# Two causal attentions, routed expert layers and a selective scan

A Trainium2 kernel in raw Bass, and a series of changes to it. Each change is traced through the code, then its result is given.

The kernel runs a chain of phases, each with its own on-chip buffers, its own semaphores and one block of per-engine instruction streams; results pass between phases through DRAM scratch tensors. `attention_phase` walks 32 groups with four `qs`/`ks`/`vs` slots: the tensor engine scores group g + 2 for its row maxima while it weighs group g, the Scalar engine applies `Exp`, and the Vector engine reduces maxima and evacuates `pO`. `experts_phase` moves row tiles through transpose, up projection, activation, second transpose and down projection with mostly two-slot buffers. Within a phase every cross-engine edge is a semaphore count, with initial credits standing for free buffers. When a phase ends, `Semaphores.__exit__` clears and frees its semaphores, except those named `sent` and `gathered`, and then issues an all-engine barrier.

## The inputs

The reference program's inputs, by name, type and shape:

~~~text
L0_attn_x: float32 [4, 1024, 256]
L0_attn_w_qkv: float32 [768, 256]
L0_attn_w_out: float32 [256, 256]
L0_ffn_norm1_w: float32 [256]
L0_ffn_norm2_w: float32 [256]
L0_ffn_Wq: float32 [256, 256]
L0_ffn_Wdkv: float32 [128, 256]
L0_ffn_Wuk: float32 [256, 128]
L0_ffn_Wuv: float32 [256, 128]
L0_ffn_Wo: float32 [256, 256]
L0_ffn_ln_g: float32 [128]
L0_ffn_ln_b: float32 [128]
L0_ffn_gate_w: float32 [4, 256]
L0_ffn_gate_b: float32 [4]
L0_ffn_W1: float32 [4, 1024, 256]
L0_ffn_b1: float32 [4, 1024]
L0_ffn_W2: float32 [4, 256, 1024]
L0_ffn_b2: float32 [4, 256]
L1_attn_A_log: float32 [256, 16]
L1_attn_W_x: float32 [96, 256]
L1_attn_W_dt: float32 [256, 64]
L1_attn_b_dt: float32 [256]
L1_attn_D_param: float32 [256]
L1_ffn_gate_w: float32 [8, 256]
L1_ffn_gate_b: float32 [8]
L1_ffn_w1: float32 [8, 256, 1024]
L1_ffn_b1: float32 [8, 1024]
L1_ffn_w2: float32 [8, 1024, 256]
L1_ffn_b2: float32 [8, 256]
~~~

## The kernel

This version passes the check below. Parts that the changes do not touch are left out, as marked.

~~~python
import math
from contextlib import ExitStack
import numpy as np
import concourse.bass as bass
from concourse import mybir
F32 = mybir.dt.float32
BF16 = mybir.dt.bfloat16
I32 = mybir.dt.int32
U32 = mybir.dt.uint32
ALU = mybir.AluOpType
ACT = mybir.ActivationFunctionType
AX = mybir.AxisListType
P = 128
BATCH, SEQ, D = 4, 1024, 256
TOK = BATCH * SEQ
H, HD = 16, 16
KC = D // P
BLK = 512
SUB = BLK // P
HPG = 4
HG = H // HPG
GROUPS = 2 * BATCH * HG
NQT = SEQ // P
TILES = TOK // P
E0, K0 = 4, 1
E1, K1 = 8, 2
PARTS = 3
SPLIT = [(0, 0), (0, 1), (1, 0), (1, 1), (0, 2), (2, 0)]
SROWS = len(SPLIT) * HD
MROWS = 2
VW = 2 * HD
MASKED = -1.0e30
LN_EPS, RMS_EPS = 1e-5, 1e-6
# ... lines 34 to 36 left out
class Semaphores:
    GPSIMD_DMAS = ("sent", "gathered")
    def __init__(self, nc, prefix):
        self.nc, self.prefix, self.held = nc, prefix, []
    def __call__(self, name):
        s = self.nc.alloc_semaphore(self.prefix + name)
        if name not in self.GPSIMD_DMAS:
            self.held.append(s)
        return s
    def __enter__(self):
        return self
    def __exit__(self, *_):
        self.nc.clear_and_free_semaphores(self.held)
        self.nc.all_engine_barrier()
class Steps:
    def __init__(self, eng, sem, turn=0, per_turn=0):
        self.eng, self.sem, self.turn, self.per_turn, self.n = eng, sem, turn, per_turn, 0
    def __call__(self, ins):
        ins.then_inc(self.sem, 1)
        self.n += 1
        self.eng.wait_ge(self.sem, self.turn * self.per_turn + self.n)
    def end(self):
        assert self.n == self.per_turn, (self.n, self.per_turn)
def project_phase(nc, T):
    with ExitStack() as ctx:
        sb = lambda n, s, d=F32: ctx.enter_context(nc.sbuf_tensor("pj_" + n, s, d))
        ps = lambda n, s, d=F32: ctx.enter_context(nc.psum_tensor("pj_" + n, s, d))
# ... lines 64 to 110 left out
        NCONST = 11
        PAIRS = 8
        @block.sync
        def _(sp):
            for dst, src in ((ident, "ident"), (cos, "cos"), (sin, "sin"), (w_qk, "w_qk"), (w_v, "w_v"),
                             (m_q, "m_q"), (m_dkv, "m_dkv"), (m_k, "m_k"), (m_v, "m_v"), (norm1, "norm1"),
                             (lng, "lng")):
                sp.dma_start(dst[:], T[src]).then_inc(consts, 16)
            for h in range(2):
                sp.dma_start(x[:, h], T["x"][0, :, SUB * h:SUB * h + SUB, :]).then_inc(x_in[h], 16)
            def turn(b, last):
                for h in range(2):
                    n = 2 * b + h
                    sp.wait_ge(normed, n + 1)
                    if not last:
                        sp.dma_start(x[:, h], T["x"][b + 1, :, SUB * h:SUB * h + SUB, :]).then_inc(x_in[h], 16)
                    sp.dma_start(T["xn"][b, :, SUB * h:SUB * h + SUB, :], xn[:, h]).then_inc(xn_stored[h], 16)
                    for s in range(PAIRS):
                        k, p = PAIRS * n + s, s % 2
                        at, qk, c = s // 4, s // 2 % 2, s % 2
                        sp.wait_ge(lo_done, k + 1)
                        for g2 in range(2):
                            sp.dma_start(
                                T["qk_parts"][at * BATCH + b, 2 * c + g2, qk].rearrange("a r t -> r a t")[
                                    :, :, BLK * h:BLK * h + BLK],
                                parts[64 * g2:64 * g2 + 64, p]).then_inc(stored[p], 16)
                        if s not in (3, 6):
                            continue
                        at = s // 6
                        sp.wait_ge(v_ev, 4 * n + 2 * at + 3)
                        for hg in range(HG):
                            sp.dma_start(
                                T["v_pad"][at * BATCH + b, hg, BLK * h:BLK * h + BLK, :].rearrange(
                                    "(j p) w -> p j w", p=P),
                                val[:, at, :, P * hg:P * hg + P]).then_inc(v_stored[at], 16)
# ... lines 146 to 250 left out
                    def values(at, half):
                        act.wait_ge(v_mm, 4 * n + 2 * at + half + 1)
                        if half == 0:
                            act.wait_ge(v_stored[at], 64 * (n + 1))
                        for j in range(2):
                            ins = a.activation(
                                val[:, at, 2 * half + j].rearrange("p (h w) -> p h w", w=VW)[:, :, 0:HD],
                                pV[:, half, D * j:D * j + D].rearrange("p (h w) -> p h w", w=HD), ACT.Copy)
                        ins.then_inc(v_ev, 1)
# ... lines 260 to 270 left out
        def _(pool):
            g = nc.gpsimd
            with pool.Fori(0, BATCH) as b:
                for h in range(2):
                    n = 2 * b + h
                    for s in range(PAIRS):
                        k, p = PAIRS * n + s, s % 2
                        pool.wait_ge(pair_rot, k + 3)
                        g.tensor_tensor(rot[:, p], tc[:, p], ts[:, p], ALU.add).then_inc(rotd, 1)
                        pool.wait_ge(hi_done, k + 1)
                        g.tensor_tensor(rest[:, p], rot[:, p], parts[:, p, 0], ALU.subtract).then_inc(rest_done, 1)
                        pool.wait_ge(mid_done, k + 1)
                        g.tensor_tensor(parts[:, p, 2], rest[:, p], parts[:, p, 1],
                                        ALU.subtract).then_inc(lo_done, 1)
        @block.tensor
        def _(pe):
# ... lines 287 to 289 left out
            with pe.Fori(0, BATCH) as b:
                for h in range(2):
# ... lines 292 to 310 left out
                    def pair(s):
# ... lines 312 to 322 left out
                        ins.then_inc(pair_mm, 1)
                    def values(at, half):
                        if half == 0 and at == 0:
                            pe.wait_ge(lat_ev, n + 1)
                        else:
                            pe.wait_ge(v_ev, 4 * n + 2 * at + half)
                        for j in range(2):
                            jj = 2 * half + j
                            if at == 0:
                                for kc in range(KC):
                                    ins = t.matmul(pV[:, half, D * j:D * j + D],
                                                   xnT[:, h, kc, P * jj:P * jj + P], w_v[:, kc],
                                                   start=kc == 0, stop=kc == KC - 1)
                            else:
                                ins = t.matmul(pV[:, half, D * j:D * j + D], latT[:, P * jj:P * jj + P],
                                               m_v[:], start=True, stop=True)
                        ins.then_inc(v_mm, 1)
# ... lines 340 to 350 left out
def attention_phase(nc, T):
    with ExitStack() as ctx:
        sb = lambda n, s, d=F32: ctx.enter_context(nc.sbuf_tensor("at_" + n, s, d))
        ps = lambda n, s, d=F32: ctx.enter_context(nc.psum_tensor("at_" + n, s, d))
        sem = ctx.enter_context(Semaphores(nc, "at_"))
        NBUF = 4
        AHEAD = 2
        masks_in = sb("masks_in", [P, 3, P])
        masks = sb("masks", [P, 3, P], BF16)
        ident, mask_q, mask_k = masks[:, 0], masks[:, 1], masks[:, 2]
        qs = sb("qs", [SROWS + MROWS, NBUF, HPG, SEQ], BF16)
        ks = sb("ks", [SROWS + MROWS, NBUF, HPG, SEQ], BF16)
        vs = sb("vs", [P, NBUF, NQT, HPG * VW])
        mp = sb("mp", [P, 2, HPG * NQT])
        mx = sb("mx", [P, HPG * NQT])
        mm = sb("mm", [P, MROWS, HPG * NQT], BF16)
# ... lines 367 to 377 left out
            "s_mm", "s_red", "mm_ready", "mt_ready", "m_out"))
        w_mm, exp_done, pv_mm, dve, out_ready = (sem(n) for n in ("w_mm", "exp", "pv_mm", "dve", "out_ready"))
        zeroed, cleared = sem("zeroed"), sem("cleared")
        out_stored = [sem("out_stored0"), sem("out_stored1")]
        block = ctx.enter_context(nc.Block())
        PIECES = [(h, qt, c) for h in range(HPG) for qt in range(NQT) for c in range((qt + 4) // 4)]
        SPREAD = 1.15
        COLUMNS = HPG * (2 * P * NQT * (NQT + 1) // 2 + P * NQT)
        NP = len(PIECES) + 2
        NW = NQT * HPG
        LOADS = 2 * len(SPLIT) + 1
        TURNS = GROUPS // NBUF
        def groups(eng, body):
            with eng.Fori(0, TURNS - 1) as i:
                for u in range(NBUF):
                    body(NBUF * i + u, u, i, False)
            for u in range(NBUF):
                body(NBUF * (TURNS - 1) + u, u, TURNS - 1, True)
        @block.sync
        def _(sp):
            sp.dma_start(masks_in[:], T["masks"]).then_inc(consts, 16)
            parts = T["qk_parts"].rearrange("a g q p r t -> (a g) q p r t")
            vals = T["v_pad"].rearrange("a g t w -> (a g) t w")
            def load(g, u):
                for n, which in enumerate(SPLIT):
                    for side, dst in enumerate((qs, ks)):
                        sp.dma_start(dst[HD * n:HD * n + HD, u],
# ... lines 405 to 425 left out
            for u in range(AHEAD):
                send_maxima(u, u)
            def body(g, u, i, last):
                if not last or u + NBUF - 1 < NBUF:
                    sp.wait_ge(pv_mm, NQT * g + 2)
                    load(g + NBUF - 1, (u + NBUF - 1) % NBUF)
                if not last or u + AHEAD < NBUF:
# ... lines 433 to 439 left out
        def _(dve_e):
            v = nc.vector
            for credit, count in ((exp_done, 2), (pv_mm, 2), (out_stored[0], 16),
                                  (out_stored[1], 16), (s_red, 2), (out_ready, 1), (m_out, 16)):
                v.sem_inc(credit, count)
            v.memset(zero[:], 0.0).then_inc(zeroed, 1)
            v.memset(ks[SROWS:SROWS + MROWS], 1.0).then_inc(ones, 1)
            v.memset(mp[:], -3.0e38).then_inc(ones, 1)
            dve_e.wait_ge(ones, 2)
            dve_e.wait_ge(consts, 16)
            v.tensor_copy(masks[:], masks_in[:]).then_inc(ones, 1)
            def maxima(g):
                for n, (h, qt, c) in enumerate(PIECES):
                    width = min(BLK, P * (qt + 1) - BLK * c)
                    dve_e.wait_ge(s_mm, NP * g + n + 1)
                    v.tensor_reduce(mp[:, c, NQT * h + qt:NQT * h + qt + 1], pS[:, n % 2, 0:width], AX.X,
                                    ALU.max).then_inc(s_red, 1)
                dve_e.wait_ge(s_red, NP * g + len(PIECES) + 2)
                step = Steps(dve_e, dve, g, 2)
                step(v.tensor_tensor(mx[:], mp[:, 0], mp[:, 1], ALU.max))
                step(v.tensor_scalar(mm[:, 0], mx[:], -1.0, None, ALU.mult))
                v.scalar_tensor_tensor(mm[:, 1], mx[:], -1.0, mm[:, 0], ALU.mult,
                                       ALU.subtract).then_inc(mm_ready, 1)
                dve_e.wait_ge(s_mm, NP * g + NP)
                dve_e.wait_ge(m_out, 16 * (g + 1))
                v.tensor_copy(mt[:], pS[0:MROWS * HPG * NQT, len(PIECES) % 2, 0:P // 2].bitcast(BF16)
# ... lines 466 to 468 left out
            for u in range(AHEAD):
                maxima(u)
            def body(g, u, i, last):
                if not last or u + AHEAD < NBUF:
                    maxima(g + AHEAD)
                dve_e.wait_ge(pv_mm, NQT * (g + 1) + 2)
                dve_e.wait_ge(out_stored[u % 2], 16 * (2 * i + u // 2 + 1))
                v.tensor_copy(outg[:, u % 2], pO[:]).then_inc(out_ready, 1)
            groups(dve_e, body)
        @block.scalar
        def _(act):
            a = nc.scalar
            scale = 1.0 / math.sqrt(HD)
            def body(g, u, i, last):
                for kt in range(NQT):
                    act.wait_ge(pv_mm, NQT * g + kt + 1)
                    for h in range(HPG):
                        e = HPG * kt + h
                        act.wait_ge(w_mm, NW * g + e + 1)
                        a.activation(w[:, kt % 2, h, 0:SEQ - P * kt], pW[:, e % 2, 0:SEQ - P * kt], ACT.Exp,
                                     scale=scale).then_inc(exp_done, 1)
            groups(act, body)
        @block.tensor
        def _(pe):
            t = nc.tensor
            pe.wait_ge(ones, 3)
            def score(g, u, n):
                h, qt, c = PIECES[n]
                width = min(BLK, P * (qt + 1) - BLK * c)
                diagonal = c == qt // 4
                pe.wait_ge(s_red, NP * g + n + 1)
                ins = t.matmul(pS[:, n % 2, 0:width], qs[0:SROWS, u, h, P * qt:P * qt + P],
                               ks[0:SROWS, u, h, BLK * c:BLK * c + width], start=True, stop=not diagonal)
                if diagonal:
                    ins = t.matmul(pS[:, n % 2, width - P:width], ident, mask_q, start=False, stop=True)
                ins.then_inc(s_mm, 1)
            def turn_maxima(g):
                n = len(PIECES)
                pe.wait_ge(s_red, NP * g + n + 1)
                pe.wait_ge(mm_ready, g + 1)
                t.transpose(pS[0:MROWS * HPG * NQT, n % 2, 0:P // 2].bitcast(BF16),
                            mm[:].rearrange("p m a -> p (m a)"), ident).then_inc(s_mm, 2)
            def weigh(g, u, kt, h, fill):
                e = HPG * kt + h
                pe.wait_ge(exp_done, NW * g + e + 1)
                at = P * kt
                keys = ks[:, u, h, at:at + P]
                first = min(BLK, SEQ - at)
                t.matmul(pW[:, e % 2, 0:first], keys, qs[:, u, h, at:at + first], start=True, stop=False)
                ins = t.matmul(pW[:, e % 2, 0:P], ident, mask_k, start=False, stop=True)
                if at + first < SEQ:
                    fill(first + P)
                    ins = t.matmul(pW[:, e % 2, BLK:SEQ - at], keys, qs[:, u, h, at + first:SEQ],
                                   start=True, stop=True)
                ins.then_inc(w_mm, 1)
                fill(SEQ - at - first if at + first < SEQ else first + P)
            def values(g, u, kt, fill):
                pe.wait_ge(exp_done, NW * g + HPG * (kt + 1) + 2)
                if kt == 0:
                    pe.wait_ge(out_ready, g + 1)
                at = P * kt
                for lo, hi in ((at, BLK), (max(BLK, at), SEQ)):
                    if lo >= hi:
                        continue
                    for h in range(HPG):
                        ins = t.matmul(pO[VW * h:VW * h + VW, lo:hi], vs[:, u, kt, VW * h:VW * h + VW],
                                       w[:, kt % 2, h, lo - at:hi - at], start=kt == 0,
                                       stop=kt == (3 if hi == BLK else NQT - 1))
                    if hi < SEQ or lo >= hi:
                        fill(HPG * (hi - lo))
                ins.then_inc(pv_mm, 1)
                fill(HPG * (SEQ - max(BLK, at)))
            for u in range(AHEAD):
                pe.wait_ge(loaded[u], 16 * LOADS)
                for n in range(len(PIECES)):
                    score(u, u, n)
                turn_maxima(u)
            def body(g, u, i, last):
                ahead = not last or u + AHEAD < NBUF
                ua = (u + AHEAD) % NBUF
                if ahead:
                    pe.wait_ge(loaded[ua], 16 * LOADS * (i + 1 + (u + AHEAD) // NBUF))
                pe.wait_ge(m_in[u], 16 * (i + 1))
                done = [0, 0]
                def fill(columns):
                    done[1] += columns
                    while ahead and done[0] < min(len(PIECES), SPREAD * len(PIECES) * done[1] / COLUMNS):
                        score(g + AHEAD, ua, done[0])
                        done[0] += 1
                for kt in range(NQT + 1):
                    if kt < NQT:
                        for h in range(HPG):
                            weigh(g, u, kt, h, fill)
                    if kt > 0:
                        values(g, u, kt - 1, fill)
                assert not ahead or done[0] == len(PIECES)
                if ahead:
                    turn_maxima(g + AHEAD)
            groups(pe, body)
def route_phase(nc, T, E, K, pre):
    NT = expert_tiles(E, K)
    NCH = TILES * K
    with ExitStack() as ctx:
        sb = lambda n, s, d=F32: ctx.enter_context(nc.sbuf_tensor(f"{pre}rt_" + n, s, d))
# ... lines 573 to 594 left out
        pC = ctx.enter_context(nc.psum_tensor(f"{pre}rt_pC", [P, NCH, E], F32))
        pN = ctx.enter_context(nc.psum_tensor(f"{pre}rt_pN", [P, NCH, E], F32))
# ... lines 597 to 600 left out
        def _(sp):
            for dst, src in ((before, "before"), (ones, "ones"), (choice, pre + "choice"),
                             (rows, pre + "rows")):
                sp.dma_start(dst[:], T[src]).then_inc(loaded, 16)
            sp.dma_start(iota_e[:], T["iota"][:, 0:E]).then_inc(loaded, 16)
            sp.dma_start(iota_t[:], T["iota"][:, 0:NT]).then_inc(loaded, 16)
            sp.wait_ge(slots_ready, 1)
            sp.dma_start(T[pre + "slots"], sloti[:]).then_inc(stored, 16)
            sp.dma_start(T[pre + "tile_expert"], tei[0:1, :]).then_inc(stored, 16)
            sp.wait_ge(stored, 32)
        @block.tensor
        def _(pe):
            pe.wait_ge(hot_ready, 1)
            flat = lambda a: a.rearrange("p c e -> p (c e)")
            nc.tensor.matmul(flat(pC[:]), before[:], flat(hot[:]), start=True, stop=True)
            nc.tensor.matmul(flat(pN[:]), ones[:], flat(hot[:]), start=True, stop=True).then_inc(counted, 1)
        @block.vector
        def _(dve_e):
# ... lines 619 to 649 left out
        def _(pool):
            pool.wait_ge(loaded, 96)
            pool.wait_ge(slots_ready, 1)
            for t in range(TILES):
                for k in range(K):
                    c = K * t + k
                    nc.gpsimd.indirect_dma_start(
                        out=T[pre + "sorted"], out_offset=bass.IndirectOffsetOnAxis(ap=sloti[:, c:c + 1], axis=0),
                        in_=rows[:, t, :], in_offset=None).then_inc(sent, 16)
            pool.wait_ge(sent, 16 * NCH)
def experts_phase(nc, T, E, K, pre, func):
    NT = expert_tiles(E, K)
    HID = 4 * D
    HC = HID // P
    NB = HID + D
    with ExitStack() as ctx:
        sb = lambda n, s, d=F32: ctx.enter_context(nc.sbuf_tensor(f"{pre}ex_" + n, s, d))
        ps = lambda n, s, d=F32: ctx.enter_context(nc.psum_tensor(f"{pre}ex_" + n, s, d))
# ... lines 668 to 694 left out
        def _(sp):
            sp.dma_start(bias[:], T[pre + "bias"]).then_inc(loaded, 16)
            sp.dma_start(ident[:], T["ident"]).then_inc(loaded, 16)
            sp.dma_start(tile_expert[:], T[pre + "tile_expert"]).then_inc(loaded, 16)
            sp.dma_start(wnorm[:], T[pre + "wnorm"]).then_inc(loaded, 16)
# ... lines 700 to 709 left out
            sp.dma_start(brow[:], T[pre + "bparts"].rearrange("e s n -> s e n")).then_inc(bias_out, 16)
            def turn(n, i, u, last):
                if not last:
                    sp.wait_ge(xt, n + 1)
                    sp.dma_start(xs[:, u], tiles_in[n + 2]).then_inc(x_in[u], 16)
                sp.wait_ge(y_ev, n + 1 + 2)
                sp.dma_start(tiles_out[n], y[:, u]).then_inc(y_out[u], 16)
            with sp.Fori(0, NT // 2 - 1) as i:
                for u in range(2):
# ... lines 719 to 721 left out
            for u in range(2):
                sp.wait_ge(y_out[u], 16 * (NT // 2 + 1))
        @block.vector
        def _(dve_e):
# ... lines 726 to 733 left out
            step(v.tensor_tensor(brest[:], bias[:], bparts[:, 0], ALU.subtract))
            step(v.tensor_copy(bparts[:, 1], brest[:]))
            for e in range(E):
                for kc in range(KC):
                    v.tensor_scalar(w1[:, e, kc], w1[:, e, kc], wnorm[:, kc:kc + 1], None, ALU.mult)
            v.tensor_tensor(bparts[:, 2], brest[:], bparts[:, 1], ALU.subtract).then_inc(ready, 1)
            def turned_rows_in(n, u):
                dve_e.wait_ge(xt, n + 1)
                v.tensor_copy(xsT[:, u], pX[:, u, 0:D]).then_inc(xt_ev, 1)
            def turn(i, last):
                for u in range(2):
                    n = 2 * i + u
                    if not (last and u == 1):
                        turned_rows_in(n + 1, 1 - u)
                    dve_e.wait_ge(ht, n + 2)
                    v.tensor_copy(hT[:, u], pT[:]).then_inc(ht_ev, 1)
                    dve_e.wait_ge(ym, n + 2)
                    dve_e.wait_ge(y_out[u], 16 * (i + 1))
                    v.tensor_copy(y[:, u], pY[:, u, 0:D]).then_inc(y_ev, 1)
            turned_rows_in(0, 0)
            with dve_e.Fori(0, NT // 2 - 1) as i:
                turn(i, False)
            turn(NT // 2 - 1, True)
        @block.scalar
        def _(act):
            with act.Fori(0, NT // 2) as i:
                for u in range(2):
                    n = 2 * i + u
                    act.wait_ge(hm, n + 1)
                    nc.scalar.activation(h[:, u], pH[:], func).then_inc(act_done, 1)
        @block.tensor
        def _(pe):
            t = nc.tensor
            pe.wait_ge(loaded, 16 * (4 + 2 * E))
            pe.wait_ge(ready, 1)
            pe.wait_ge(bias_out, 32)
            def rows(n, i, u):
                pe.wait_ge(x_in[u], 16 * (i + 1))
                for kc in range(KC):
                    ins = t.transpose(pX[:, u, P * kc:P * kc + P], xs[:, u, P * kc:P * kc + P], ident[:])
                ins.then_inc(xt, 1)
            def up(n, u):
                e = pe.value_load(tile_expert[0:1, bass.ds(n, 1)], min_val=0, max_val=E - 1)
                pe.wait_ge(xt_ev, n + 2)
                pe.wait_ge(act_done, n + 1)
                for c in range(2):
# ... lines 780 to 791 left out
            def down(n, u):
                e = pe.value_load(tile_expert[0:1, bass.ds(n, 1)], min_val=0, max_val=E - 1)
                pe.wait_ge(ht_ev, n + 2)
                pe.wait_ge(y_ev, n + 1)
                t.matmul(pY[:, u, 0:D], one3[:], brow[:, e, HID:NB], start=True, stop=False)
                for c in range(HC):
                    ins = t.matmul(pY[:, u, 0:D], hT[:, u, P * c:P * c + P], w2[:, e, c], start=False,
                                   stop=c == HC - 1)
                ins.then_inc(ym, 1)
            rows(0, 0, 0)
            up(0, 0)
            def turn(i, last):
                for u in range(2):
                    n = 2 * i + u
                    more = not (last and u == 1)
                    if more:
                        rows(n + 1, i + u, 1 - u)
                    turn_hidden(n, u)
                    if more:
                        up(n + 1, 1 - u)
                    down(n, u)
# ... lines 813 to 815 left out
def denominators_phase(nc, T):
    with ExitStack() as ctx:
        den = ctx.enter_context(nc.sbuf_tensor("dn_den", [P, SEQ], F32))
# ... lines 819 to 823 left out
        def _(sp):
            sp.dma_start(den[:], sums[:, HD, :]).then_inc(loaded, 16)
            sp.wait_ge(ready, 1)
            sp.dma_start(T["rden"].rearrange("g j t -> (g j) t"), den[:]).then_inc(stored, 16)
            sp.wait_ge(stored, 16)
        @block.vector
        def _(dve_e):
            dve_e.wait_ge(loaded, 16)
            nc.vector.reciprocal(den[:], den[:]).then_inc(ready, 1)
def mix_phase(nc, T, second):
    E, K, pre = (E1, K1, "b_") if second else (E0, K0, "a_")
    NBLK = TOK // BLK
    with ExitStack() as ctx:
        sb = lambda n, s, d=F32: ctx.enter_context(nc.sbuf_tensor(f"{pre}mx_" + n, s, d))
        ps = lambda n, s, d=F32: ctx.enter_context(nc.psum_tensor(f"{pre}mx_" + n, s, d))
# ... lines 839 to 881 left out
        NCONST = 5 if second else 5
# ... lines 883 to 924 left out
        def _(pool):
            g = nc.gpsimd
            pool.wait_ge(consts, 16 * NCONST)
            if second:
                for n in range(NBLK):
                    for j in range(SUB):
                        g.indirect_dma_start(
                            out=moe[:, SUB * n + j, :], out_offset=None, in_=T["a_y"],
                            in_offset=bass.IndirectOffsetOnAxis(ap=slots[:, SUB * n + j:SUB * n + j + 1], axis=0)
                        ).then_inc(gathered, 16)
                    pool.wait_ge(gathered, 16 * SUB * (n + 1))
                    pool.sem_inc(in_a, 1)
            else:
                with pool.Fori(0, NBLK) as n:
                    pool.wait_ge(in_a, 16 * 40 * (n + 1))
                    g.tensor_tensor(att[:, 1], att[:, 1], rden[:, 1], ALU.mult).then_inc(norm1, 1)
                    pool.wait_ge(x2_done, 4 * n + 4)
                    g.tensor_tensor(sumx[:], x[:], x2[:], ALU.add).then_inc(summed, 1)
        @block.vector
        def _(dve_e):
# ... lines 945 to 1015 left out
            if second:
                dve_e.wait_ge(exp_out, 1)
                v.tensor_scalar(gap[:], weights[:, 1], 1.0, None, ALU.add).then_inc(dve2, 1)
                dve_e.wait_ge(dve2, 1)
                v.reciprocal(weights[:, 0], gap[:]).then_inc(dve2, 1)
# ... lines 1021 to 1025 left out
        def _(act):
            a = nc.scalar
            with act.Fori(0, NBLK) as n:
                act.wait_ge(var_ready, n + 1)
                a.activation(rs[:, 1], rs[:, 0], ACT.Sqrt).then_inc(root_ready, 1)
                for kc in range(KC):
                    act.wait_ge(turned, 2 * n + kc + 1)
                    if second:
                        act.wait_ge(rows_st, 32 * (n + 1))
                    a.activation(rowsT[:, kc], pT[:, kc], ACT.Copy).then_inc(turned_ev, 1)
            if second:
                act.wait_ge(top_ready, NBLK)
                a.activation(weights[:, 1], gap[:], ACT.Exp).then_inc(exp_out, 1)
        @block.tensor
        def _(pe):
            t = nc.tensor
            pe.wait_ge(consts, 16 * NCONST)
            pe.wait_ge(scaled, 2)
            with pe.Fori(0, NBLK) as n:
                if not second:
                    pe.wait_ge(norm0, n + 1)
                    pe.wait_ge(norm1, n + 1)
                    for j in range(SUB):
                        pe.wait_ge(base_c, 4 * n + j + 1)
                        for at in (1, 0):
                            for hg in range(HG):
                                ins = t.matmul(pM[:, j % 2, D * (1 - at):D * (1 - at) + D],
                                               att[:, at, hg, P * j:P * j + P], wo[:, at, hg],
                                               start=hg == 0, stop=hg == HG - 1)
                        ins.then_inc(mm, 1)
                pe.wait_ge(rows_ready, n + 1)
                for kc in range(KC):
                    for j in range(SUB):
                        ins = t.transpose(pT[:, kc, P * j:P * j + P], rows[:, j, P * kc:P * kc + P], ident[:])
                    ins.then_inc(turned, 1)
                pe.wait_ge(turned_ev, 2 * n + 2)
                for j in range(SUB):
                    for kc in range(KC):
                        ins = t.matmul(pL[:, j], rowsT[:, kc, P * j:P * j + P], gate[:, kc],
                                       start=kc == 0, stop=kc == KC - 1)
                ins.then_inc(lm, 1)
def selective_scan_phase(nc, T):
    NS = 16
    RANK = 64
    with ExitStack() as ctx:
        sb = lambda n, s, d=F32: ctx.enter_context(nc.sbuf_tensor("ss_" + n, s, d))
        ps = lambda n, s, d=F32: ctx.enter_context(nc.psum_tensor("ss_" + n, s, d))
        sem = ctx.enter_context(Semaphores(nc, "ss_"))
        ident = sb("ident", [P, P])
        sel_in = sb("sel_in", [3 * 2 * NS, 2 * NS, P])
        sel = sb("sel", [3 * 2 * NS, 2 * NS, P], BF16)
        w_x = sb("w_x", [P, KC, RANK + 3 * 2 * NS])
        w_dt = sb("w_dt", [RANK, KC, P])
        b_dt = sb("b_dt", [P, KC])
        d_par = sb("d_par", [P, KC])
        a_log = sb("a_log", [P, KC, NS])
# ... lines 1082 to 1105 left out
        dt_ready, bc_mm, ab_done, hs_done, hc_done, y_done, y_fin, yt_mm, yt_ev, y_out = (sem(n) for n in (
            "dt", "bc_mm", "ab", "hs", "hc", "y", "y_fin", "yt_mm", "yt_ev", "y_out"))
        dtu_done, chain, dbu_done = sem("dtu"), sem("chain"), sem("dbu")
        block = ctx.enter_context(nc.Block())
        @block.sync
        def _(sp):
            for dst, src in ((ident, "ident"), (sel_in, "sel"), (w_x, "w_x"), (w_dt, "w_dt"), (b_dt, "b_dt"),
                             (d_par, "d_par"), (a_log, "a_log")):
                sp.dma_start(dst[:], T[src]).then_inc(consts, 16)
            with sp.Fori(0, BATCH) as b:
                sp.wait_ge(y_fin, 2 * b + 2)
                sp.dma_start(uT[:], T["uT"][:, :, bass.ds(SEQ * b, SEQ)]).then_inc(u_in, 16)
                sp.wait_ge(yt_ev, 4 * (b + 1) + 4)
                sp.dma_start(T["ym"][:, bass.ds(NQT * b, NQT), :], yt[:]).then_inc(y_out, 16)
            sp.wait_ge(y_out, 16 * (BATCH + 1))
        @block.tensor
        def _(pe):
            t = nc.tensor
            pe.wait_ge(consts, 16 * 7)
            with pe.Fori(0, BATCH) as b:
                pe.wait_ge(u_in, 16 * (b + 1))
# ... lines 1127 to 1142 left out
                ins.then_inc(dt_mm, 1)
                pe.wait_ge(stack, b + 1)
                pe.wait_ge(z_done, 2 * b + 2)
                for n in range(NS):
                    if n >= 2:
                        pe.wait_ge(hc_done, 2 * NS * b + 2 * (n - 2) + 2)
                    for s in range(2):
                        cols = slice(BLK * s, BLK * s + BLK)
# ... lines 1151 to 1163 left out
        def _(act):
            a = nc.scalar
            act.wait_ge(consts, 16 * 7)
            a.activation(a_neg[:], a_log[:], ACT.Exp).then_inc(a_e, 1)
            with act.Fori(0, BATCH) as b:
                act.wait_ge(rows_mm, b + 1)
                a.activation(dtr[:], pB[0:RANK, 0], ACT.Copy).then_inc(rows_ev, 1)
                a.activation(bc[:], pC[0:6 * NS, 0], ACT.Copy).then_inc(rows_ev, 1)
                act.wait_ge(dt_mm, b + 1)
                for kc in range(KC):
                    a.activation(z[:, kc], (pB if kc == 0 else pC)[:, 1], ACT.Identity,
                                 bias=b_dt[:, kc:kc + 1]).then_inc(z_done, 1)
                act.wait_ge(z_done, 2 * b + 2)
                a.activation(ez[:], z[:], ACT.Abs).then_inc(chain, 1)
                act.wait_ge(chain, 2 * b + 1)
                a.activation(ez[:], ez[:], ACT.Exp, scale=-1.0).then_inc(chain, 1)
                act.wait_ge(ln_in, b + 1)
                a.activation(dt[:], wz[:], ACT.Ln).then_inc(ln_out, 1)
                act.wait_ge(dt_ready, b + 1)
                act.wait_ge(a_n, 1)
                for n in range(NS):
                    for kc in range(KC):
                        m = 2 * n + kc
                        act.wait_ge(hs_done, 2 * NS * b + m + 1)
                        a.activation(abar[:, m % 2], dt[:, kc], ACT.Exp,
                                     scale=a_neg[:, kc, n:n + 1]).then_inc(ab_done, 1)
                for q in range(4):
                    act.wait_ge(yt_mm, 4 * b + q + 1)
                    if q == 0:
                        act.wait_ge(y_out, 16 * (b + 1))
                    a.activation(yt[:, 2 * q:2 * q + 2, :], (pB, pC)[q // 2][:, q % 2, 0:2 * D].rearrange(
                        "p (j d) -> p j d", d=D), ACT.Copy).then_inc(yt_ev, 1)
        @block.vector
        def _(dve_e):
            v = nc.vector
            for credit, count in ((y_fin, 2), (yt_ev, 4), (y_out, 16), (hs_done, 2), (y_done, 2)):
                v.sem_inc(credit, count)
            dve_e.wait_ge(consts, 16 * 7)
            v.tensor_copy(sel[:], sel_in[:])
            dve_e.wait_ge(a_e, 1)
            v.tensor_scalar(a_neg[:], a_neg[:], -1.0, None, ALU.mult).then_inc(a_n, 1)
            with dve_e.Fori(0, BATCH) as b:
                step = Steps(dve_e, dve, b, 7)
                dve_e.wait_ge(rows_ev, 2 * b + 2)
                step(v.tensor_copy(bch[:], bc[:]))
# ... lines 1209 to 1211 left out
                v.tensor_copy(bcs[32:64], bcm[32:64])
                v.tensor_tensor(bcs[64:96], bcr[64:96], bcm[64:96], ALU.subtract).then_inc(stack, 1)
                dve_e.wait_ge(chain, 2 * b + 2)
                v.tensor_scalar(wz[:], ez[:], 1.0, None, ALU.add).then_inc(ln_in, 1)
                dve_e.wait_ge(ln_in, b + 1)
                step(v.scalar_tensor_tensor(ez[:], wz[:], -1.0, ez[:], ALU.add, ALU.subtract))
# ... lines 1218 to 1227 left out
                for n in range(NS):
                    for kc in range(KC):
                        m = 2 * n + kc
                        k = 2 * NS * b + m
                        dve_e.wait_ge(bc_mm, NS * b + n + 1)
                        v.tensor_tensor(dbu[:, m % 2], dtu[:, kc], pB[:, n % 2], ALU.mult).then_inc(dbu_done, 1)
                        dve_e.wait_ge(dbu_done, k + 1)
# ... lines 1235 to 1242 left out
        def _(pool):
            with pool.Fori(0, BATCH) as b:
                pool.wait_ge(dtu_done, b + 1)
                for m in range(2 * NS):
                    k = 2 * NS * b + m
                    pool.wait_ge(hc_done, k + 1)
                    pool.wait_ge(y_done, k + 1)
                    ins = nc.gpsimd.tensor_tensor(y[:, m % 2], y[:, m % 2], hc[:, m % 2], ALU.add)
                    ins.then_inc(y_done, 1)
                pool.wait_ge(y_done, 2 * NS * (b + 1) + 2)
                pool.sem_inc(y_fin, 2)
def final_phase(nc, T):
    with ExitStack() as ctx:
        sb = lambda n, s, d=F32: ctx.enter_context(nc.sbuf_tensor("fi_" + n, s, d))
# ... lines 1257 to 1267 left out
        NBLK = TOK // BLK
        block = ctx.enter_context(nc.Block())
        @block.sync
        def _(sp):
            sp.dma_start(slots[:], T["b_slots"]).then_inc(consts, 16)
            sp.dma_start(weights[:], T["weights"]).then_inc(consts, 16)
            for n in range(NBLK):
                u = n % 2
                if n >= 2:
                    sp.wait_ge(done, n - 1)
                sp.dma_start(res[:, u], T["res"][:, SUB * n:SUB * n + SUB, :]).then_inc(r_in[u], 16)
                sp.dma_start(ym[:, u], T["ym"][:, SUB * n:SUB * n + SUB, :]).then_inc(r_in[u], 16)
                if n >= 1:
                    sp.wait_ge(done, n)
                    sp.dma_start(T["out"][:, SUB * (n - 1):SUB * n, :], out[:, 1 - u]).then_inc(stored[1 - u], 16)
            sp.wait_ge(done, NBLK)
            sp.dma_start(T["out"][:, SUB * (NBLK - 1):, :], out[:, 1]).then_inc(stored[1], 16)
            for u in range(2):
                sp.wait_ge(stored[u], 16 * NBLK // 2)
        @block.gpsimd
        def _(pool):
            pool.wait_ge(consts, 32)
            for n in range(NBLK):
                if n >= 2:
                    pool.wait_ge(done, n - 1)
                for j in range(SUB):
                    for k in range(K1):
                        c = K1 * (SUB * n + j) + k
                        nc.gpsimd.indirect_dma_start(
                            out=ex[:, n % 2, j, k, :], out_offset=None, in_=T["b_y"],
                            in_offset=bass.IndirectOffsetOnAxis(ap=slots[:, c:c + 1], axis=0)).then_inc(gathered, 16)
                pool.wait_ge(gathered, 16 * SUB * K1 * (n + 1))
                pool.sem_inc(g_done, 1)
        @block.vector
        def _(dve_e):
            v = nc.vector
            step = Steps(dve_e, dve)
            dve_e.wait_ge(consts, 32)
            for n in range(NBLK):
                u = n % 2
                dve_e.wait_ge(r_in[u], 32 * (n // 2 + 1))
                if n >= 2:
                    dve_e.wait_ge(stored[u], 16 * (n // 2))
                step(v.tensor_tensor(out[:, u], res[:, u], ym[:, u], ALU.add))
                dve_e.wait_ge(g_done, n + 1)
                for k in range(K1):
                    for j in range(SUB):
                        ins = v.scalar_tensor_tensor(out[:, u, j], ex[:, u, j, k], weights[:, k, SUB * n + j:
                                                     SUB * n + j + 1], out[:, u, j], ALU.mult, ALU.add)
                    if k < K1 - 1:
                        step(ins)
                ins.then_inc(done, 1)
def shape_constants():
    half = HD // 2
    freq = (np.float32(1.0) / np.float32(10000.0) ** (np.arange(half, dtype=np.float32) / np.float32(half)))
    angle = np.arange(SEQ, dtype=np.float32)[None, :] * freq.astype(np.float32)[:, None]
    row = np.arange(P) % HD
    cos = np.cos(angle)[row % half]
    sin = np.sin(angle)[row % half] * np.where(row < half, -1, 1)[:, None]
    later = np.where(np.arange(P)[None, :] > np.arange(P)[:, None], np.float32(MASKED), np.float32(0))
    count = np.arange(P, dtype=np.float32)
    sel = np.zeros((3, 32, 32, P), np.float32)
    sel[:, np.arange(32), np.arange(32)] = 1
    return {"sel": sel.reshape(96, 32, P), "before": (count[:, None] < count[None, :]).astype(np.float32), "ones": np.ones((P, P), np.float32),
            "iota": np.tile(count, (P, 1)), "masks": np.ascontiguousarray(np.stack([np.eye(P, dtype=np.float32), later, later.T], 1)),
            "ident": np.eye(P, dtype=np.float32), "cos": cos.astype(np.float32), "sin": sin.astype(np.float32)}
def turned_rows(w):
    w = w.reshape(-1, 2, HD // 2, w.shape[-1])
    return w[:, ::-1].reshape(-1, w.shape[-1])
def lhs_pair(w):
    w = np.asarray(w)
# ... lines 1339 to 1400 left out
SCRATCH = {
# ... lines 1402 to 1409 left out
    "xn": ((BATCH, P, NQT, D), F32),
    "qk_parts": ((2 * BATCH, HG, 2, PARTS, HPG * HD, SEQ), BF16),
    "m_rows": ((GROUPS, MROWS, HPG * SEQ), BF16),
    "att": ((GROUPS, P, SEQ), F32),
    "v_pad": ((2 * BATCH, HG, SEQ, HPG * VW), F32),
}
INPUTS = ("x", "ident", "cos", "sin", "w_qk", "w_v", "m_q", "m_dkv", "m_k", "m_v", "norm1", "lng", "masks", "before", "ones", "iota", "a_w1", "a_w2", "a_bias", "a_wnorm", "b_w1", "b_w2",
          "b_bias", "b_wnorm", "wo", "a_gate", "a_gbias", "a_gnorm", "b_gate", "b_gbias", "b_gnorm", "w_x",
          "w_dt", "b_dt", "d_par", "a_log", "sel")
def build_program(nc, T):
    project_phase(nc, T)
    attention_phase(nc, T)
    denominators_phase(nc, T)
# ... lines 1423 to 1430 left out
def kernel(**inputs):
# ... lines 1432 to 1436 left out
    for name in INPUTS:
        a = np.ascontiguousarray(laid[name])
        arrays["in_" + name] = a
        T[name] = nc.dram_tensor("in_" + name, a.shape, mybir.dt.from_np(a.dtype), kind="ExternalInput").ap()
    for name, (shape, dtype) in SCRATCH.items():
        T[name] = nc.dram_tensor("scratch_" + name, shape, dtype).ap()
    T["out"] = nc.dram_tensor("out", (P, TILES, D), F32, kind="ExternalOutput").ap()
# ... lines 1444 to 1448 left out
~~~

## The check

Each version is built for the chip and then run in the instruction-level simulator with its race detector on. The run must end, and the outputs must be finite and agree with the reference within bounds. A version can fail by a data race (a PSUM bank conflict among them), a semaphore race, a deadlock, NaN or inf, wrong values, a read of memory that it has not written, or a refusal by the build. The simulator fills memory that was never written with NaN and refuses most reads of bytes that still belong to an earlier tile.

## Change 1, to the kernel above

~~~diff
--- before.py
+++ after.py
@@ -381,8 +381,6 @@
         out_stored = [sem("out_stored0"), sem("out_stored1")]
         block = ctx.enter_context(nc.Block())
         PIECES = [(h, qt, c) for h in range(HPG) for qt in range(NQT) for c in range((qt + 4) // 4)]
-        SPREAD = 1.15
-        COLUMNS = HPG * (2 * P * NQT * (NQT + 1) // 2 + P * NQT)
         NP = len(PIECES) + 2
         NW = NQT * HPG
         LOADS = 2 * len(SPLIT) + 1
@@ -507,22 +505,20 @@
                 pe.wait_ge(s_red, NP * g + n + 1)
                 pe.wait_ge(mm_ready, g + 1)
                 t.transpose(pS[0:MROWS * HPG * NQT, n % 2, 0:P // 2].bitcast(BF16),
-                            mm[:].rearrange("p m a -> p (m a)"), ident).then_inc(s_mm, 2)
-            def weigh(g, u, kt, h, fill):
+                            mm[:].rearrange("p m a -> p (m a)"), ident[:]).then_inc(s_mm, 2)
+            def weigh(g, u, kt, h):
                 e = HPG * kt + h
                 pe.wait_ge(exp_done, NW * g + e + 1)
                 at = P * kt
                 keys = ks[:, u, h, at:at + P]
                 first = min(BLK, SEQ - at)
                 t.matmul(pW[:, e % 2, 0:first], keys, qs[:, u, h, at:at + first], start=True, stop=False)
-                ins = t.matmul(pW[:, e % 2, 0:P], ident, mask_k, start=False, stop=True)
+                ins = t.matmul(pW[:, e % 2, 0:P], ident[:], mask_k[:], start=False, stop=True)
                 if at + first < SEQ:
-                    fill(first + P)
                     ins = t.matmul(pW[:, e % 2, BLK:SEQ - at], keys, qs[:, u, h, at + first:SEQ],
                                    start=True, stop=True)
                 ins.then_inc(w_mm, 1)
-                fill(SEQ - at - first if at + first < SEQ else first + P)
-            def values(g, u, kt, fill):
+            def values(g, u, kt):
                 pe.wait_ge(exp_done, NW * g + HPG * (kt + 1) + 2)
                 if kt == 0:
                     pe.wait_ge(out_ready, g + 1)
@@ -534,10 +530,7 @@
                         ins = t.matmul(pO[VW * h:VW * h + VW, lo:hi], vs[:, u, kt, VW * h:VW * h + VW],
                                        w[:, kt % 2, h, lo - at:hi - at], start=kt == 0,
                                        stop=kt == (3 if hi == BLK else NQT - 1))
-                    if hi < SEQ or lo >= hi:
-                        fill(HPG * (hi - lo))
                 ins.then_inc(pv_mm, 1)
-                fill(HPG * (SEQ - max(BLK, at)))
             for u in range(AHEAD):
                 pe.wait_ge(loaded[u], 16 * LOADS)
                 for n in range(len(PIECES)):
@@ -549,19 +542,18 @@
                 if ahead:
                     pe.wait_ge(loaded[ua], 16 * LOADS * (i + 1 + (u + AHEAD) // NBUF))
                 pe.wait_ge(m_in[u], 16 * (i + 1))
-                done = [0, 0]
-                def fill(columns):
-                    done[1] += columns
-                    while ahead and done[0] < min(len(PIECES), SPREAD * len(PIECES) * done[1] / COLUMNS):
-                        score(g + AHEAD, ua, done[0])
-                        done[0] += 1
+                n = 0
                 for kt in range(NQT + 1):
-                    if kt < NQT:
-                        for h in range(HPG):
-                            weigh(g, u, kt, h, fill)
+                    for h in range(HPG):
+                        if kt < NQT:
+                            weigh(g, u, kt, h)
+                        if ahead:
+                            for _ in range(2):
+                                if n < len(PIECES):
+                                    score(g + AHEAD, ua, n)
+                                    n += 1
                     if kt > 0:
-                        values(g, u, kt - 1, fill)
-                assert not ahead or done[0] == len(PIECES)
+                        values(g, u, kt - 1)
                 if ahead:
                     turn_maxima(g + AHEAD)
             groups(pe, body)
@@ -737,23 +729,13 @@
                 for kc in range(KC):
                     v.tensor_scalar(w1[:, e, kc], w1[:, e, kc], wnorm[:, kc:kc + 1], None, ALU.mult)
             v.tensor_tensor(bparts[:, 2], brest[:], bparts[:, 1], ALU.subtract).then_inc(ready, 1)
-            def turned_rows_in(n, u):
-                dve_e.wait_ge(xt, n + 1)
-                v.tensor_copy(xsT[:, u], pX[:, u, 0:D]).then_inc(xt_ev, 1)
-            def turn(i, last):
+            with dve_e.Fori(0, NT // 2) as i:
                 for u in range(2):
                     n = 2 * i + u
-                    if not (last and u == 1):
-                        turned_rows_in(n + 1, 1 - u)
+                    dve_e.wait_ge(xt, n + 1)
+                    v.tensor_copy(xsT[:, u], pX[:, u, 0:D]).then_inc(xt_ev, 1)
                     dve_e.wait_ge(ht, n + 2)
                     v.tensor_copy(hT[:, u], pT[:]).then_inc(ht_ev, 1)
-                    dve_e.wait_ge(ym, n + 2)
-                    dve_e.wait_ge(y_out[u], 16 * (i + 1))
-                    v.tensor_copy(y[:, u], pY[:, u, 0:D]).then_inc(y_ev, 1)
-            turned_rows_in(0, 0)
-            with dve_e.Fori(0, NT // 2 - 1) as i:
-                turn(i, False)
-            turn(NT // 2 - 1, True)
         @block.scalar
         def _(act):
             with act.Fori(0, NT // 2) as i:
@@ -761,6 +743,9 @@
                     n = 2 * i + u
                     act.wait_ge(hm, n + 1)
                     nc.scalar.activation(h[:, u], pH[:], func).then_inc(act_done, 1)
+                    act.wait_ge(ym, n + 2)
+                    act.wait_ge(y_out[u], 16 * (i + 1))
+                    nc.scalar.activation(y[:, u], pY[:, u, 0:D], ACT.Copy).then_inc(y_ev, 1)
         @block.tensor
         def _(pe):
             t = nc.tensor
~~~

The change issues `score` at a fixed two per `weigh` slot instead of through `fill`, and moves the experts' `y` copy from the Vector engine to the Scalar engine, restoring a plain Vector loop. Two things are to be checked: whether all `PIECES` of a group are scored before its `turn_maxima`, and whether the Scalar engine's `ym` wait can always be met before its next `h` activation.

`PIECES` has 12 entries per head, one each for `qt` 0 to 3 and two each for `qt` 4 to 7, so 48 in all. The new loop has 9 × 4 = 36 slots with up to two scores each, room for 72. `n` reaches 48 in the 24th slot, at `kt` 5, and `n < len(PIECES)` stops it there. `turn_maxima(g + AHEAD)` stands after the loop, so all 48 precede it, and each `score` keeps its own `s_red` wait.

After `h` of tile n the Scalar engine waits for `down(n)`. The tensor engine issues `rows(n + 1)`, `turn_hidden(n)`, `up(n + 1)`, `down(n)`. `up` of tile 0 waits `act_done` 1 before any `h` exists, so `up(n + 1)` asks for no `h` beyond tile n. The Vector loop copies `hT` of n, then `xsT` of n + 1; both sources are issued before `up(n + 1)`. `down(0)` likewise waits `y_ev` 1 before any copy, so `down(n)` needs none beyond n - 1. The wait is always met, and `pY` has one reader.

Verdict: it passes the check.

Result: the version passed the check.

## Change 2, on top of change 1

~~~diff
--- before.py
+++ after.py
@@ -355,9 +355,9 @@
         sem = ctx.enter_context(Semaphores(nc, "at_"))
         NBUF = 4
         AHEAD = 2
-        masks_in = sb("masks_in", [P, 3, P])
-        masks = sb("masks", [P, 3, P], BF16)
-        ident, mask_q, mask_k = masks[:, 0], masks[:, 1], masks[:, 2]
+        ident = sb("ident", [P, P], BF16)
+        mask_q = sb("mask_q", [P, P], BF16)
+        mask_k = sb("mask_k", [P, P], BF16)
         qs = sb("qs", [SROWS + MROWS, NBUF, HPG, SEQ], BF16)
         ks = sb("ks", [SROWS + MROWS, NBUF, HPG, SEQ], BF16)
         vs = sb("vs", [P, NBUF, NQT, HPG * VW])
@@ -393,7 +393,8 @@
                 body(NBUF * (TURNS - 1) + u, u, TURNS - 1, True)
         @block.sync
         def _(sp):
-            sp.dma_start(masks_in[:], T["masks"]).then_inc(consts, 16)
+            for dst, src in ((ident, "identb"), (mask_q, "mask_q"), (mask_k, "mask_k")):
+                sp.dma_start(dst[:], T[src]).then_inc(consts, 16)
             parts = T["qk_parts"].rearrange("a g q p r t -> (a g) q p r t")
             vals = T["v_pad"].rearrange("a g t w -> (a g) t w")
             def load(g, u):
@@ -444,8 +445,6 @@
             v.memset(ks[SROWS:SROWS + MROWS], 1.0).then_inc(ones, 1)
             v.memset(mp[:], -3.0e38).then_inc(ones, 1)
             dve_e.wait_ge(ones, 2)
-            dve_e.wait_ge(consts, 16)
-            v.tensor_copy(masks[:], masks_in[:]).then_inc(ones, 1)
             def maxima(g):
                 for n, (h, qt, c) in enumerate(PIECES):
                     width = min(BLK, P * (qt + 1) - BLK * c)
@@ -489,7 +488,8 @@
         @block.tensor
         def _(pe):
             t = nc.tensor
-            pe.wait_ge(ones, 3)
+            pe.wait_ge(consts, 48)
+            pe.wait_ge(ones, 2)
             def score(g, u, n):
                 h, qt, c = PIECES[n]
                 width = min(BLK, P * (qt + 1) - BLK * c)
@@ -498,7 +498,7 @@
                 ins = t.matmul(pS[:, n % 2, 0:width], qs[0:SROWS, u, h, P * qt:P * qt + P],
                                ks[0:SROWS, u, h, BLK * c:BLK * c + width], start=True, stop=not diagonal)
                 if diagonal:
-                    ins = t.matmul(pS[:, n % 2, width - P:width], ident, mask_q, start=False, stop=True)
+                    ins = t.matmul(pS[:, n % 2, width - P:width], ident[:], mask_q[:], start=False, stop=True)
                 ins.then_inc(s_mm, 1)
             def turn_maxima(g):
                 n = len(PIECES)
@@ -1094,7 +1094,7 @@
         block = ctx.enter_context(nc.Block())
         @block.sync
         def _(sp):
-            for dst, src in ((ident, "ident"), (sel_in, "sel"), (w_x, "w_x"), (w_dt, "w_dt"), (b_dt, "b_dt"),
+            for dst, src in ((ident, "ident"), (sel, "sel"), (w_x, "w_x"), (w_dt, "w_dt"), (b_dt, "b_dt"),
                              (d_par, "d_par"), (a_log, "a_log")):
                 sp.dma_start(dst[:], T[src]).then_inc(consts, 16)
             with sp.Fori(0, BATCH) as b:
@@ -1183,8 +1183,6 @@
             v = nc.vector
             for credit, count in ((y_fin, 2), (yt_ev, 4), (y_out, 16), (hs_done, 2), (y_done, 2)):
                 v.sem_inc(credit, count)
-            dve_e.wait_ge(consts, 16 * 7)
-            v.tensor_copy(sel[:], sel_in[:])
             dve_e.wait_ge(a_e, 1)
             v.tensor_scalar(a_neg[:], a_neg[:], -1.0, None, ALU.mult).then_inc(a_n, 1)
             with dve_e.Fori(0, BATCH) as b:
@@ -1309,12 +1307,14 @@
     row = np.arange(P) % HD
     cos = np.cos(angle)[row % half]
     sin = np.sin(angle)[row % half] * np.where(row < half, -1, 1)[:, None]
+    import ml_dtypes
     later = np.where(np.arange(P)[None, :] > np.arange(P)[:, None], np.float32(MASKED), np.float32(0))
+    bf = lambda m: m.astype(ml_dtypes.bfloat16)
     count = np.arange(P, dtype=np.float32)
     sel = np.zeros((3, 32, 32, P), np.float32)
     sel[:, np.arange(32), np.arange(32)] = 1
-    return {"sel": sel.reshape(96, 32, P), "before": (count[:, None] < count[None, :]).astype(np.float32), "ones": np.ones((P, P), np.float32),
-            "iota": np.tile(count, (P, 1)), "masks": np.ascontiguousarray(np.stack([np.eye(P, dtype=np.float32), later, later.T], 1)),
+    return {"sel": bf(sel.reshape(96, 32, P)), "before": (count[:, None] < count[None, :]).astype(np.float32), "ones": np.ones((P, P), np.float32),
+            "iota": np.tile(count, (P, 1)), "identb": bf(np.eye(P, dtype=np.float32)), "mask_q": bf(later), "mask_k": bf(later.T),
             "ident": np.eye(P, dtype=np.float32), "cos": cos.astype(np.float32), "sin": sin.astype(np.float32)}
 def turned_rows(w):
     w = w.reshape(-1, 2, HD // 2, w.shape[-1])
@@ -1398,7 +1398,8 @@
     "att": ((GROUPS, P, SEQ), F32),
     "v_pad": ((2 * BATCH, HG, SEQ, HPG * VW), F32),
 }
-INPUTS = ("x", "ident", "cos", "sin", "w_qk", "w_v", "m_q", "m_dkv", "m_k", "m_v", "norm1", "lng", "masks", "before", "ones", "iota", "a_w1", "a_w2", "a_bias", "a_wnorm", "b_w1", "b_w2",
+INPUTS = ("x", "ident", "cos", "sin", "w_qk", "w_v", "m_q", "m_dkv", "m_k", "m_v", "norm1", "lng", "identb",
+          "mask_q", "mask_k", "before", "ones", "iota", "a_w1", "a_w2", "a_bias", "a_wnorm", "b_w1", "b_w2",
           "b_bias", "b_wnorm", "wo", "a_gate", "a_gbias", "a_gnorm", "b_gate", "b_gbias", "b_gnorm", "w_x",
           "w_dt", "b_dt", "d_par", "a_log", "sel")
 def build_program(nc, T):
~~~

The change loads the attention masks and `sel` as bf16 inputs straight into their buffers, dropping the Vector engine's casts and its `consts` wait in `selective_scan_phase`. Two things are to be checked: whether the tensor engine's waits on `consts` and `ones` cover all it reads at start, and whether `a_e` orders every constant the Vector engine reads in `selective_scan_phase` after its DMA.

Three DMAs fill `ident`, `mask_q` and `mask_k`, each adding 16 to `consts`, and the tensor engine waits `consts, 48`. The DMA page of the Trainium skill says that only a full count shows that all data has landed; 48 is the full sum. Source and destination are both bf16, so the sync queue casts nothing. `ones` now gets two increments, from the memsets of `ks[SROWS:SROWS + MROWS]` and `mp`, and the wait is `ones, 2`. The remaining rows of `qs` and `ks` that `score` reads come under `loaded[u]`. Everything read at start is covered.

In `selective_scan_phase` seven DMAs raise `consts` to 112. The Scalar engine waits `16 * 7` before the `Exp` that writes `a_neg` and increments `a_e`. The Vector engine waits `a_e, 1` first, so it stands behind all seven loads as well as that write. `sel` is now one of the seven destinations, `[96, 32, 128]` bf16 on both sides, and the tensor engine has its own `consts, 16 * 7`. `sel_in` is left allocated but has no reader.

Verdict: it passes the check.

Result: the version passed the check.

## Change 3, on top of change 1

This one passes the check and is taken as given; a later change starts from it.

~~~diff
--- before.py
+++ after.py
@@ -505,7 +505,7 @@
                 pe.wait_ge(s_red, NP * g + n + 1)
                 pe.wait_ge(mm_ready, g + 1)
                 t.transpose(pS[0:MROWS * HPG * NQT, n % 2, 0:P // 2].bitcast(BF16),
-                            mm[:].rearrange("p m a -> p (m a)"), ident[:]).then_inc(s_mm, 2)
+                            mm[:].rearrange("p m a -> p (m a)"), ident).then_inc(s_mm, 2)
             def weigh(g, u, kt, h):
                 e = HPG * kt + h
                 pe.wait_ge(exp_done, NW * g + e + 1)
@@ -513,7 +513,7 @@
                 keys = ks[:, u, h, at:at + P]
                 first = min(BLK, SEQ - at)
                 t.matmul(pW[:, e % 2, 0:first], keys, qs[:, u, h, at:at + first], start=True, stop=False)
-                ins = t.matmul(pW[:, e % 2, 0:P], ident[:], mask_k[:], start=False, stop=True)
+                ins = t.matmul(pW[:, e % 2, 0:P], ident, mask_k, start=False, stop=True)
                 if at + first < SEQ:
                     ins = t.matmul(pW[:, e % 2, BLK:SEQ - at], keys, qs[:, u, h, at + first:SEQ],
                                    start=True, stop=True)
~~~

## Change 4, on top of change 3

~~~diff
--- before.py
+++ after.py
@@ -1183,8 +1183,6 @@
             v = nc.vector
             for credit, count in ((y_fin, 2), (yt_ev, 4), (y_out, 16), (hs_done, 2), (y_done, 2)):
                 v.sem_inc(credit, count)
-            dve_e.wait_ge(consts, 16 * 7)
-            v.tensor_copy(sel[:], sel_in[:])
             dve_e.wait_ge(a_e, 1)
             v.tensor_scalar(a_neg[:], a_neg[:], -1.0, None, ALU.mult).then_inc(a_n, 1)
             with dve_e.Fori(0, BATCH) as b:
@@ -1309,7 +1307,9 @@
     row = np.arange(P) % HD
     cos = np.cos(angle)[row % half]
     sin = np.sin(angle)[row % half] * np.where(row < half, -1, 1)[:, None]
+    import ml_dtypes
     later = np.where(np.arange(P)[None, :] > np.arange(P)[:, None], np.float32(MASKED), np.float32(0))
+    bf = lambda m: m.astype(ml_dtypes.bfloat16)
     count = np.arange(P, dtype=np.float32)
     sel = np.zeros((3, 32, 32, P), np.float32)
     sel[:, np.arange(32), np.arange(32)] = 1
~~~

The change removes the Vector engine's `consts` wait and its copy of `sel_in` into `sel` in `selective_scan_phase`, and defines a bf16 helper `bf` in `shape_constants`. Two things are to be checked: whether the `a_e` wait orders the Vector engine's reads of constants after their DMAs, and whether some instruction writes `sel` before the tensor engine reads it.

The Scalar engine executes `act.wait_ge(consts, 16 * 7)` before the `Exp` that increments `a_e`. Seven DMAs add 16 each, so 112 means that all have landed, and the Vector engine's `dve_e.wait_ge(a_e, 1)` stands behind that. Its reads of loaded constants remain ordered without its own `consts` wait.

The load list still says `(sel_in, "sel")`, so the second DMA fills the float32 `sel_in`. The bf16 `sel` is a separate `[96, 32, 128]` allocation, and its one writer was the deleted `v.tensor_copy(sel[:], sel_in[:])`. The helper `bf` in `shape_constants` is defined but never called; it neither changes the input nor redirects the DMA.

The tensor engine's `consts, 16 * 7`, `stack` and `z_done` waits are all met, since none of them counted that copy. It then reads `sel`, whose bytes this phase has not written and which still hold a buffer of an earlier phase, released when that phase's `ExitStack` closed. The simulator refuses that read; a chip would multiply by the stale contents and produce wrong values.

Verdict: it reads memory that it has not written, or goes out of bounds.

Result: the version read memory that it had not written, or went out of bounds.

~~~text
RuntimeError: Attempt to read data for sbuf tensor ss_sel (id: 155) accessed memory that's potentially conflicting with
  - b_rt_rows (line 564, 
~~~

## Change 5, on top of change 2

~~~diff
--- before.py
+++ after.py
@@ -47,7 +47,6 @@
         return self
     def __exit__(self, *_):
         self.nc.clear_and_free_semaphores(self.held)
-        self.nc.all_engine_barrier()
 class Steps:
     def __init__(self, eng, sem, turn=0, per_turn=0):
         self.eng, self.sem, self.turn, self.per_turn, self.n = eng, sem, turn, per_turn, 0
@@ -1057,7 +1056,6 @@
         ps = lambda n, s, d=F32: ctx.enter_context(nc.psum_tensor("ss_" + n, s, d))
         sem = ctx.enter_context(Semaphores(nc, "ss_"))
         ident = sb("ident", [P, P])
-        sel_in = sb("sel_in", [3 * 2 * NS, 2 * NS, P])
         sel = sb("sel", [3 * 2 * NS, 2 * NS, P], BF16)
         w_x = sb("w_x", [P, KC, RANK + 3 * 2 * NS])
         w_dt = sb("w_dt", [RANK, KC, P])
~~~

The change drops `all_engine_barrier` after `clear_and_free_semaphores` in `Semaphores.__exit__`, and removes the `sel_in` allocation from `selective_scan_phase`. Two things are to be checked: whether no remaining instruction names `sel_in`, and whether no engine can wait on or increment a semaphore of the next phase before the clear of the semaphore it reuses has finished.

In the version this starts from, the load list of `selective_scan_phase` names `(sel, "sel")` and the Vector engine has no copy from `sel_in`. Removing that allocation therefore leaves no instruction without its buffer, and this place holds.

`__exit__` now ends with `clear_and_free_semaphores(self.held)`. The freed numbers are open to the next phase's `alloc_semaphore`, and `attention_phase` follows `project_phase`. Each engine has its own instruction stream, and the architecture page of the Trainium skill says that streams synchronize only through semaphores. The sync engine's first act in `attention_phase` is the `identb` DMA with `.then_inc(consts, 16)`, and no wait stands before it. Nothing makes it follow the clear of the number that `consts` reuses.

The increment of 16 can thus land first and be wiped by the clear. The two other mask DMAs then bring `consts` to 32, while the tensor engine needs `consts, 48` and would wait forever. The Vector engine's opening `v.sem_inc(credit, count)` calls are exposed in the same way.

Verdict: it fails with a semaphore race.

Result: the version failed with a semaphore race.

~~~text
SemaphoreRace: SP (I-1443) increments semaphore 100:at_consts from 0 to 16 but is not ordered after Pool (I-1439), which cleared it: on hardware the increment may land before that and be discarded.
~~~
